# A change to a kernel

A Trainium2 kernel in raw Bass. Each change is traced through the code before it is run; then its result is given, and at the end why.

## The inputs

The reference program's inputs, by name, type and shape:

~~~text
x: float32 [16, 256, 512]
ctx_2048: float32 [16, 256, 512]
g_xattn: float32 [1]
g_ffn: float32 [1]
L0_xattn_time_decay: float32 [512]
L0_xattn_time_first: float32 [512]
L0_ffn_W1: float32 [2048, 512]
L0_ffn_W2: float32 [512, 2048]
L0_ffn_W3: float32 [2048, 512]
~~~

## The kernel

This version passes the check below. Parts that the changes do not touch are left out, as marked.

~~~python
from contextlib import ExitStack
import numpy as np
import concourse.bass as bass
from concourse import mybir
F32 = mybir.dt.float32
F16 = mybir.dt.float16
BF16 = mybir.dt.bfloat16
I32 = mybir.dt.int32
ALU = mybir.AluOpType
ACT = mybir.ActivationFunctionType
P = 128
B, T, D, H = 16, 256, 512, 2048
TOK = 512
NB = TOK // T
CHUNKS = B * T // TOK
RUNS = CHUNKS + 1
KT = D // P
SLOTS = H // P
LAG = 2
HBUF = 4
EPS = 1e-5
F16_MAX = 65504.0
RSQRT_MAGIC = float(0x5F3759DF)
NEWTON = 3
LN_STEPS = 2 + 3 * NEWTON
WP = 4
PW = H // WP
FLYS = (3, 2, 2, 3)
STAT_STEP = [(0, 1), (2, 0), (11, 1), (13, 0)]
FRONT1_END = 11
SPLIT_SLOT = {1: 6, 2: 7, 4: 8, 6: 9, 8: 10, 10: 11}
LO_ON_VECTOR = (2, 3, 4, 5, 7, 9, 11)
def flamingo_block(nc, x_in, v_in, tdf_in, gx_in, gf_in, w1_in, w3_in, w2_in, had_in, out):
    with ExitStack() as ctx:
        def sb(name, shape, dt):
            return ctx.enter_context(nc.sbuf_tensor(name, shape, dt))
        def ps(name, shape):
            return ctx.enter_context(nc.psum_tensor(name, shape, F32))
        def sem(name):
            return ctx.enter_context(nc.semaphore(name))
# ... lines 41 to 47 left out
        ea = sb("ea", [P, KT, TOK], F32)
        eb = sb("eb", [P, KT, TOK], F32)
# ... lines 50 to 65 left out
        had = sb("hadamard", [P, 2, P], F32)
        ones = sb("ones", [P, P], F32)
        cc = sb("cc", [P, 6, KT], F32)
        td, tf, exp_td, decay, bias_a, bias_b = (cc[:, i, :] for i in range(6))
        gt = sb("gt", [P, 4], F32)
        def last_pieces(w):
            return w[:, WP // 2:, :, :].rearrange("p a k n -> p (a k n)").bitcast(F32)
        raw = [x1[:, 1, :, :].rearrange("p k n -> p (k n)"), xn[:, 1, :],
               work[:, 0:4 * TOK], work[:, 4 * TOK:8 * TOK]]
        fw = [(last_pieces(w3h), last_pieces(w3l)), (last_pieces(w1h), last_pieces(w1l))]
        po = ps("po", [P, KT, TOK])
        pg = ps("pg", [P, TOK])
        pl = ps("pl", [P, TOK])
        pst = ps("pst", [P, 2, TOK])
# ... lines 80 to 83 left out
        out_stored = [sem("out_stored0"), sem("out_stored1")]
        ones_set, biases = sem("ones_set"), sem("biases")
        cst_exp, cst_tanh, cst_decay = sem("cst_exp"), sem("cst_tanh"), sem("cst_decay")
        had_mm = sem("had_mm")
        had_read = sem("had_read")
        fly_add, fly_sub = sem("fly_add"), sem("fly_sub")
        raw_hi, raw_clamped = sem("raw_hi"), sem("raw_clamped")
        raw_lo_vector, raw_lo_pool = sem("raw_lo_vector"), sem("raw_lo_pool")
        pair_sum, chan_sum = sem("pair_sum"), sem("chan_sum")
        stat = sem("stat")
        centred, squared, normed = sem("centred"), sem("squared"), sem("normed")
        newton = sem("newton")
        exp_a, exp_b = sem("exp_a"), sem("exp_b")
        weighed = sem("weighed")
        scan_b, scan_a = sem("scan_b"), sem("scan_a")
# ... lines 99 to 105 left out
        down_tail, tail_stored = sem("down_tail"), sem("tail_stored")
        def wait(eng, s, count):
            if not isinstance(count, int) or count > 0:
                eng.wait_ge(s, count)
        class Run:
            def __init__(self, r, par=0, turn=0):
                self.r, self.par, self.turn = r, par, turn
                self.half = isinstance(r, int) and r < 2
                self.cols = slice(r * T, r * T + T) if self.half else slice(0, TOK)
                self.n = T if self.half else TOK
                self.batches = (r,) if self.half else range(NB)
            def previous(self):
                return Run(0) if self.half else Run(self.r - 1, 1 - self.par)
            def tile(self, j):
                return self.r * SLOTS + (j + 1)
            def downs(self, j):
                if self.half and self.r == 0:
                    return j + 1
                return self.r * SLOTS + (j + 1 - LAG)
            def nth(self, k, of):
                return self.r * of + (k + 1)
        def run_loop(eng, body, last=RUNS - 1):
            with eng.Fori(0, (last - 2) // 2) as i:
                for k in range(2):
                    body(Run(i * 2 + (2 + k), 1 - k, i))
        def front_steps(run, j):
            if not run.half:
                ahead = Run(run.r + 1, 1 - run.par, run.turn)
                return [(ahead, j)]
            at, start, end = run.r * SLOTS + j, FRONT1_END + 1, 2 * SLOTS - 1
            return ([(Run(1), e) for e in range(SLOTS) if e * FRONT1_END // (SLOTS - 1) == at] +
                    [(Run(2, 1), e) for e in range(SLOTS)
                     if start + e * (end - start) // (SLOTS - 1) == at])
        pieces = [("w1", 0), ("w3", 0)] + [("w2", q) for q in range(KT)]
        pieces += [(w, p) for p in range(1, WP) for w in ("w1", "w3")]
        W2_0, LATE = 2, 2 + KT
        place = [2, 3] + [0, 1] * (len(pieces) // 2 - 1)
        loads = [place[:n + 1].count(place[n]) for n in range(len(pieces))]
        parts = {"w1": (w1h, w1l), "w3": (w3h, w3l), "w2": (w2h, w2l)}
        def wait_split(eng, n):
            on_vector = sum(m < n for m in LO_ON_VECTOR)
            wait(eng, raw_lo_vector, on_vector)
            wait(eng, raw_lo_pool, n - on_vector)
        def hi_of(n):
            return parts[pieces[n][0]][0][:, pieces[n][1], :, :].rearrange("p a b -> p (a b)")
        def lo_of(n):
            return parts[pieces[n][0]][1][:, pieces[n][1], :, :].rearrange("p a b -> p (a b)")
        def split_source(n):
            q = n - W2_0
            return fw[q % 2][FLYS[q] % 2] if pieces[n][0] == "w2" else raw[place[n]]
        def weights_lo(eng, n, done):
            eng.wait_ge(raw_clamped, n + 1)
            eng.tensor_tensor(lo_of(n), split_source(n), hi_of(n), ALU.subtract).then_inc(done, 1)
        def butterfly(eng, q, stage, op, half, done):
            if stage == 0:
                eng.wait_ge(had_read, KT * q + KT)
                if q >= 2:
                    wait_split(eng, W2_0 + q - 1)
            else:
                eng.wait_ge(fly_add, sum(FLYS[:q]) + stage)
                eng.wait_ge(fly_sub, sum(FLYS[:q]) + stage)
            src, dst = (fw[q % 2][(stage + i) % 2] for i in range(2))
            inner = P << (FLYS[q] - 1 - stage)
            a = src.rearrange("p (o h i) -> p o h i", h=2, i=inner)
            b = dst.rearrange("p (o h i) -> p o h i", h=2, i=inner)
            eng.tensor_tensor(b[:, :, half, :], a[:, :, 0, :], a[:, :, 1, :], op).then_inc(done, 1)
        block = ctx.enter_context(nc.Block())
        @block.sync
        def _(sp):
            raw_in = {"w1": w1_in, "w3": w3_in, "w2": w2_in}
            def load_weights(n):
                if W2_0 + 2 <= n < LATE + 2:
                    sp.wait_ge(had_mm, KT * (n - W2_0 - 1))
                elif n >= LATE + 2:
                    wait_split(sp, n - 1)
                w, p = pieces[n]
                sp.dma_start(raw[place[n]], raw_in[w][p]).then_inc(raw_loaded[place[n]], 16)
            def load_half(dst, src, half, loaded):
                cols = slice(half * T, half * T + T)
                sp.dma_start(dst[:, :, cols], src[0][:, :, cols]).then_inc(loaded[half], 16)
            def load(c):
                sp.wait_ge(x1_done, c * KT + KT)
                sp.dma_start(xin[:, :, :], x_in[c]).then_inc(x_loaded, 16)
                sp.wait_ge(num_done, c * KT + KT)
                sp.dma_start(v[:, :, :], v_in[c]).then_inc(v_loaded, 16)
            def store(c, par):
                sp.wait_ge(final, c * KT + KT)
                sp.dma_start(out[c], x1[:, par, :, :]).then_inc(out_stored[par], 16)
            def steady(run):
                store(run.r - 2, 1 - run.par)
                load(run.r + 1)
# ... lines 197 to 218 left out
            for d in range(KT):
                sp.wait_ge(final, CHUNKS * KT - KT + d + 1)
                sp.dma_start(out[CHUNKS - 1][:, d, :], x1[:, 1, d, :]).then_inc(tail_stored, 16)
            sp.wait_ge(out_stored[0], 16 * (CHUNKS // 2))
            sp.wait_ge(out_stored[1], 16 * (CHUNKS // 2 - 1))
            sp.wait_ge(tail_stored, 16 * KT)
        @block.tensor
        def _(pe):
            def statistic(run, k):
                bank = pst[:, k % 2, run.cols]
                if run.half:
                    if k == 0:
                        pe.wait_ge(x_half[run.r], 16)
                    elif k == 2:
                        pe.wait_ge(x1_done, run.nth(KT - 1, KT))
                    else:
                        pe.wait_ge(squared, run.nth(k // 2, 2))
                    src = (xin, eb, x1[:, 0, :, :], eb)[k][:, :, run.cols]
                    for t in range(KT):
                        mm = pe.matmul(bank, ones[:, :], src[:, t, :], start=(t == 0),
                                       stop=(t == KT - 1))
                    mm.then_inc(stat, 1)
                else:
                    pe.wait_ge(chan_sum, run.nth(k, 4) - 8)
                    if k % 2 == 0:
                        pe.wait_ge(centred, run.nth(k // 2, 2) - 1)
                    pe.matmul(bank, ones[:, :], psum2[:, 0, :], start=True, stop=True).then_inc(stat, 1)
            def hadamard(q, g):
                bits = KT - 1 if FLYS[q] == 2 else KT // 2
                n = W2_0 + q
                pe.wait_ge(raw_loaded[place[n]], 16 * loads[n])
                if True:
                    wait(pe, had_read, KT * (q - 1) + g + 1)
                    sources = [s for s in range(KT) if (s ^ g) & ~bits == 0]
                    for s in sources:
                        negated = bin(g & s & bits).count("1") % 2
                        mm = pe.matmul(po[:, g, :], had[:, negated, :],
                                       raw[place[n]][:, s * TOK:(s + 1) * TOK],
                                       start=(s == sources[0]), stop=(s == sources[-1]))
                    mm.then_inc(had_mm, 1)
            def up(run, j, wh, wl, bank, freed, done):
                wait(pe, freed, run.tile(j - 1))
                piece, col = j // (PW // P), j % (PW // P) * P
                for k in range(KT):
                    hi, lo = wh[:, piece, k, col:col + P], wl[:, piece, k, col:col + P]
                    nh, nl = xnh[run.par][:, k, run.cols], xnl[run.par][:, k, run.cols]
                    pe.matmul(bank[:, 0:run.n], hi, nh, start=(k == 0), stop=False)
                    pe.matmul(bank[:, 0:run.n], hi, nl, start=False, stop=False)
                    mm = pe.matmul(bank[:, 0:run.n], lo, nh, start=False, stop=(k == KT - 1))
                mm.then_inc(done, 1)
            def down_tile(run, j, d):
                b, first = j % HBUF, j == 0 and not (run.half and run.r == 1)
                acc, h, l = po[:, d, run.cols], hh[:, b, run.cols], hl[:, b, run.cols]
                pe.matmul(acc, w2h[:, d, j, :], h, start=first, stop=False, skip_group_check=True)
                pe.matmul(acc, w2h[:, d, j, :], l, start=False, stop=False, skip_group_check=True)
                return pe.matmul(acc, w2l[:, d, j, :], h, start=False, stop=(j == SLOTS - 1),
                                 skip_group_check=True)
            def down_product(run, j):
                pe.wait_ge(hid_hi, run.tile(j))
                pe.wait_ge(hid_lo, run.tile(j))
                for d in range(KT):
                    if j == 0 and not run.half:
                        pe.wait_ge(final, run.nth(d, KT) - 2 * KT)
                    mm = down_tile(run, j, d)
                mm.then_inc(down, 1)
            def ffn(run, front=True):
                pe.wait_ge(xn_hi, run.nth(0, 1))
                pe.wait_ge(xn_lo, run.nth(0, 1))
                for j in range(SLOTS):
                    steps = front_steps(run, j) if front else []
                    if run.half and run.r == 0:
                        if j % (PW // P) == 0:
                            wait_split(pe, LATE + 2 * (j * P // PW) if j else W2_0)
                        if j == LAG:
                            wait_split(pe, LATE)
                    up(run, j, w1h, w1l, pg, gated, gate)
                    for ahead, step in steps:
                        if (step, 0) in STAT_STEP:
                            statistic(ahead, STAT_STEP.index((step, 0)))
                    up(run, j, w3h, w3l, pl, hidden, lin)
                    for ahead, step in steps:
                        if (step, 1) in STAT_STEP:
                            statistic(ahead, STAT_STEP.index((step, 1)))
                    if j >= LAG:
                        down_product(run, j - LAG)
                    elif not run.half:
                        down_product(run.previous(), SLOTS - LAG + j)
            pe.wait_ge(ones_set, 1)
            statistic(Run(0), 0)
            statistic(Run(0), 1)
            pe.wait_ge(had_loaded, 16)
            for q in range(2):
                for g in range(KT):
                    hadamard(q, g)
# ... lines 313 to 325 left out
            for d in range(KT):
                for j in range(SLOTS - LAG, SLOTS):
                    pe.wait_ge(hid_hi, last.tile(j))
                    pe.wait_ge(hid_lo, last.tile(j))
                    mm = down_tile(last, j, d)
                mm.then_inc(down_tail, 1)
        @block.scalar
        def _(act):
            def squares(run, k):
                act.wait_ge(centred, run.nth(k, 2))
                act.activation(eb[:, :, run.cols], xc[:, :, run.cols], ACT.Square).then_inc(squared, 1)
            def exps(run, e, bias, done):
                act.wait_ge(normed, run.nth(0, 2))
                for k in range(KT):
                    act.activation(e[:, k, run.cols], xc[:, k, run.cols], ACT.Exp,
                                   bias=bias[:, k:k + 1]).then_inc(done, 1)
            def norm_hi(run):
                act.wait_ge(normed, run.nth(1, 2))
                if not run.half:
                    act.wait_ge(lin, run.tile(-1) - SLOTS)
                act.copy(xnh[run.par][:, :, run.cols], xc[:, :, run.cols]).then_inc(xn_hi, 1)
            def tanh(run, j):
                act.wait_ge(gate, run.tile(j))
                wait(act, gated, run.tile(j - 2))
                act.activation(th[:, j % 2, 0:run.n], pg[:, 0:run.n], ACT.Tanh,
                               scale=0.5).then_inc(tanhed, 1)
            def weights_hi(n):
                if pieces[n][0] == "w2":
                    flown = sum(FLYS[:n - W2_0 + 1])
                    act.wait_ge(fly_add, flown)
                    act.wait_ge(fly_sub, flown)
                else:
                    act.wait_ge(raw_loaded[place[n]], 16 * loads[n])
                if n == LATE + 2:
                    wait_split(act, LATE)
                act.copy(hi_of(n), split_source(n)).then_inc(raw_hi, 1)
            def read_hadamard(q):
                if q >= 2:
                    act.wait_ge(fly_add, sum(FLYS[:q - 1]))
                    act.wait_ge(fly_sub, sum(FLYS[:q - 1]))
                    if FLYS[q - 2] % 2 == 0:
                        wait_split(act, W2_0 + q - 1)
                for g in range(KT):
                    act.wait_ge(had_mm, KT * q + g + 1)
                    act.mul(fw[q % 2][0][:, g * TOK:(g + 1) * TOK], po[:, g, :],
                            float(0.5 / np.sqrt(H))).then_inc(had_read, 1)
            def front_step(run, step):
                if step == 0:
                    squares(run, 0)
                elif step == 3:
                    exps(run, ea, bias_a, exp_a)
                    exps(run, eb, bias_b, exp_b)
                elif step == 11:
                    squares(run, 1)
                elif step == 14:
                    norm_hi(run)
            def ffn(run, front=True):
                for j in range(SLOTS):
                    tanh(run, j)
                    if run.half and run.r == 0:
                        if j == 0:
                            weights_hi(LATE - 1)
                        if j in SPLIT_SLOT:
                            weights_hi(SPLIT_SLOT[j])
                    for ahead, step in front_steps(run, j) if front else []:
                        front_step(ahead, step)
            act.wait_ge(const_loaded, 48)
            act.activation(exp_td, td, ACT.Exp).then_inc(cst_exp, 1)
            act.activation(gt[:, 2:4], gt[:, 0:2], ACT.Tanh).then_inc(cst_tanh, 1)
            act.wait_ge(cst_exp, 1)
            act.activation(decay, exp_td, ACT.Exp, scale=-1.0).then_inc(cst_decay, 1)
            act.wait_ge(biases, 2)
# ... lines 398 to 416 left out
        def _(dve):
            def centre(run, k):
                dve.wait_ge(stat, run.nth(2 * k, 4))
                if k == 0:
                    wait(dve, xn_hi, run.r)
                    wait(dve, xn_lo, run.r)
                else:
                    dve.wait_ge(x1_done, run.nth(KT - 1, KT))
                src = (xin if k == 0 else x1[:, run.par, :, :])[:, :, run.cols]
                mean = pst[:, 0:1, run.cols].to_broadcast([P, KT, run.n])
                dve.tensor_tensor(xc[:, :, run.cols], src, mean, ALU.subtract).then_inc(centred, 1)
            def rsqrt(run, k):
                base = run.r * (2 * LN_STEPS)
                at = k * LN_STEPS
                ve, rs, nt = (buf[:, 0:run.n] for buf in (var_eps, rstd, newton_tmp))
                dve.wait_ge(stat, run.nth(2 * k + 1, 4))
                dve.tensor_scalar(ve, pst[:, 1, run.cols], EPS, None, ALU.add).then_inc(newton, 1)
                dve.wait_ge(newton, base + (at + 1))
                dve.tensor_scalar(rs.bitcast(I32), ve.bitcast(I32), -0.5, RSQRT_MAGIC,
                                  ALU.mult, ALU.add).then_inc(newton, 1)
                for s in range(NEWTON):
                    step = at + 2 + 3 * s
                    dve.wait_ge(newton, base + step)
                    dve.tensor_tensor(nt, rs, rs, ALU.mult).then_inc(newton, 1)
                    dve.wait_ge(newton, base + (step + 1))
                    dve.scalar_tensor_tensor(out=nt, in0=nt, scalar=-0.5, in1=ve,
                                             op0=ALU.mult, op1=ALU.mult).then_inc(newton, 1)
                    dve.wait_ge(newton, base + (step + 2))
                    dve.scalar_tensor_tensor(out=rs, in0=nt, scalar=1.5, in1=rs,
                                             op0=ALU.add, op1=ALU.mult).then_inc(newton, 1)
            def normalise(run, k):
                dve.wait_ge(newton, run.nth(k, 2) * LN_STEPS)
                dve.wait_ge(squared, run.nth(k, 2))
                scale = rstd[:, 0:run.n].unsqueeze(1).to_broadcast([P, KT, run.n])
                dve.tensor_tensor(xc[:, :, run.cols], xc[:, :, run.cols], scale,
                                  ALU.mult).then_inc(normed, 1)
            def weigh(run):
                if run.half:
                    dve.wait_ge(v_half[run.r], 16)
                else:
                    dve.wait_ge(v_loaded, run.r * 16 - 16)
                cols = run.cols
                dve.wait_ge(exp_b, run.nth(KT - 1, KT))
                dve.tensor_tensor(bv[:, :, cols], eb[:, :, cols], v[:, :, cols],
                                  ALU.mult).then_inc(weighed, 1)
                dve.wait_ge(exp_a, run.nth(KT - 1, KT))
                dve.tensor_tensor(v[:, :, cols], ea[:, :, cols], v[:, :, cols],
                                  ALU.mult).then_inc(weighed, 1)
            def scan(run, buf, done):
                dve.wait_ge(weighed, run.nth(1, 2))
                for k in range(KT):
                    for b in run.batches:
                        seq = buf[:, k, b * T:(b + 1) * T]
                        last = dve.tensor_tensor_scan(seq, decay[:, k:k + 1].to_broadcast([P, T]), seq,
                                                      0.0, ALU.mult, ALU.add)
                    last.then_inc(done, 1)
            def reciprocal(run, k):
                dve.wait_ge(den_done, run.nth(k, KT))
                dve.reciprocal(eb[:, k, run.cols], eb[:, k, run.cols]).then_inc(rec_done, 1)
            def residual(run, k):
                dve.wait_ge(y_done, run.nth(k, KT))
                if k == 0 and not run.half:
                    wait_split(dve, len(pieces))
                dve.scalar_tensor_tensor(out=x1[:, run.par, k, run.cols], in0=bv[:, k, run.cols],
                                         scalar=gt[:, 2:3], in1=xin[:, k, run.cols], op0=ALU.mult,
                                         op1=ALU.add).then_inc(x1_done, 1)
            def norm_lo(run):
                dve.wait_ge(xn_hi, run.nth(0, 1))
                dve.tensor_tensor(xnl[run.par][:, :, run.cols], xc[:, :, run.cols],
                                  xnh[run.par][:, :, run.cols], ALU.subtract).then_inc(xn_lo, 1)
            def gate_times(run, j):
                wait(dve, hidden, run.tile(j - 1))
                dve.wait_ge(tanhed, run.tile(j))
                dve.scalar_tensor_tensor(out=ug[:, 0:run.n], in0=th[:, j % 2, 0:run.n], scalar=1.0,
                                         in1=pg[:, 0:run.n], op0=ALU.add,
                                         op1=ALU.mult).then_inc(gated, 1)
            def times_lin(run, j):
                dve.wait_ge(lin, run.tile(j))
                dve.wait_ge(gated, run.tile(j))
                wait(dve, hid_lo, run.tile(j - 2))
                dve.tensor_tensor(hf[:, j % 2, run.cols], ug[:, 0:run.n], pl[:, 0:run.n],
                                  ALU.mult).then_inc(hidden, 1)
            def hidden_hi(run, j):
                if not run.half or j >= HBUF:
                    dve.wait_ge(down, run.downs(j - HBUF))
                dve.wait_ge(hidden, run.tile(j))
                dve.tensor_scalar(hh[:, j % HBUF, run.cols], hf[:, j % 2, run.cols], F16_MAX, -F16_MAX,
                                  ALU.min, ALU.max).then_inc(hid_hi, 1)
            def finish(c, par, d, done, count):
                dve.wait_ge(done, count)
                dve.scalar_tensor_tensor(out=x1[:, par, d, :], in0=po[:, d, :], scalar=gt[:, 3:4],
                                         in1=x1[:, par, d, :], op0=ALU.mult,
                                         op1=ALU.add).then_inc(final, 1)
            def clamp(n):
                dve.wait_ge(raw_hi, n + 1)
                dve.tensor_scalar(hi_of(n), hi_of(n), F16_MAX, -F16_MAX, ALU.min,
                                  ALU.max).then_inc(raw_clamped, 1)
            def sums(q, stage):
                butterfly(dve, q, stage, ALU.add, 0, fly_add)
            def front_step_early(run, step):
                if step == 3:
                    normalise(run, 0)
                if 7 <= step <= 10:
                    reciprocal(run, step - 7)
                if step == 14:
                    normalise(run, 1)
            def front_step_late(run, step):
                if step == 0:
                    centre(run, 0)
                elif step == 2:
                    rsqrt(run, 0)
                elif step == 4:
                    weigh(run)
                elif step == 5:
                    scan(run, ea, scan_b)
                elif step == 6:
                    scan(run, v, scan_a)
                    if not isinstance(run.r, int):
                        dve.wait_ge(out_stored[run.par], run.turn * 16 + 16)
                elif 7 <= step <= 10:
                    residual(run, step - 7)
                elif step == 11:
                    centre(run, 1)
                elif step == 13:
                    rsqrt(run, 1)
                elif step == 14:
                    norm_lo(run)
            def ffn(run, front=True):
                for j in range(SLOTS):
                    steps = front_steps(run, j) if front else []
                    if j == LAG and not run.half:
                        for d in range(KT):
                            finish(run.r - 2, 1 - run.par, d, down, run.downs(-1))
                    gate_times(run, j)
                    if j > 0:
                        hidden_hi(run, j - 1)
                    elif not run.half or run.r > 0:
                        hidden_hi(run.previous(), SLOTS - 1)
                    if run.half and run.r == 0 and j in SPLIT_SLOT:
                        clamp(SPLIT_SLOT[j])
                    for ahead, step in steps[:1]:
                        front_step_early(ahead, step)
                    times_lin(run, j)
                    if run.half and run.r == 0 and j == 0:
                        for stage in range(FLYS[-1]):
                            sums(KT - 1, stage)
                        clamp(LATE - 1)
                        weights_lo(dve, LATE - 1, raw_lo_vector)
                    for ahead, step in steps[:1]:
                        front_step_late(ahead, step)
                    for ahead, step in steps[1:]:
                        front_step_early(ahead, step)
                        front_step_late(ahead, step)
                    if run.half and run.r == 0 and SPLIT_SLOT.get(j) in LO_ON_VECTOR:
                        weights_lo(dve, SPLIT_SLOT[j], raw_lo_vector)
            dve.memset(ones[:, :], 1.0 / D).then_inc(ones_set, 1)
            dve.wait_ge(const_loaded, 48)
            dve.tensor_scalar(bias_a, tf, -1.0, 0.0, ALU.mult, ALU.min).then_inc(biases, 1)
            dve.tensor_scalar(bias_b, tf, 0.0, None, ALU.min).then_inc(biases, 1)
            dve.wait_ge(cst_tanh, 1)
            dve.wait_ge(cst_decay, 1)
            a = Run(0)
            centre(a, 0)
            clamp(0)
            rsqrt(a, 0)
            normalise(a, 0)
            clamp(1)
            sums(0, 0)
            weigh(a)
            scan(a, ea, scan_b)
            scan(a, v, scan_a)
# ... lines 588 to 590 left out
            for k in range(KT):
                residual(a, k)
            sums(0, 2)
            centre(a, 1)
            sums(1, 0)
            sums(1, 1)
            rsqrt(a, 1)
            normalise(a, 1)
            clamp(2)
            norm_lo(a)
            weights_lo(dve, 2, raw_lo_vector)
            sums(2, 0)
            clamp(3)
            weights_lo(dve, 3, raw_lo_vector)
            sums(2, 1)
            clamp(4)
            weights_lo(dve, 4, raw_lo_vector)
            ffn(a)
            ffn(Run(1))
            run_loop(dve, ffn)
            last = Run(RUNS - 1, 1)
# ... lines 612 to 616 left out
        def _(pool):
            def channel_sum(run, k):
                if k == 0:
                    pool.wait_ge(x_loaded, run.r * 16 - 16)
                elif k == 2:
                    pool.wait_ge(x1_done, run.nth(KT - 1, KT))
                else:
                    pool.wait_ge(squared, run.nth(k // 2, 2))
                pool.wait_ge(stat, run.nth(k, 4) - 1)
                src = (xin[:, :, :], eb[:, :, :], x1[:, run.par, :, :], eb[:, :, :])[k]
                pool.tensor_tensor(psum2[:, :, :], src[:, 0:2, :], src[:, 2:4, :],
                                   ALU.add).then_inc(pair_sum, 1)
                pool.wait_ge(pair_sum, run.nth(k, 4) - 8)
                pool.tensor_tensor(psum2[:, 0, :], psum2[:, 0, :], psum2[:, 1, :],
                                   ALU.add).then_inc(chan_sum, 1)
            def add_state(run, k, term, state, scanned, done):
                pool.wait_ge(scanned, run.nth(k, KT))
                t = term[:, k, run.cols].rearrange("p (b t) -> p b t", t=T)
                s = state[:, k, run.cols].rearrange("p (b t) -> p b t", t=T)
                pool.tensor_tensor(t[:, :, 1:T], t[:, :, 1:T], s[:, :, 0:T - 1], ALU.add)
                pool.tensor_tensor(t[:, :, 0:1], t[:, :, 0:1], s[:, :, 0:1],
                                   ALU.add).then_inc(done, 1)
            def quotient(run, k):
                pool.wait_ge(rec_done, run.nth(k, KT))
                pool.wait_ge(num_done, run.nth(k, KT))
                pool.tensor_tensor(bv[:, k, run.cols], bv[:, k, run.cols], eb[:, k, run.cols],
                                   ALU.mult).then_inc(y_done, 1)
            def hidden_lo(run, j):
                if not run.half or j >= HBUF:
                    pool.wait_ge(down, run.downs(j - HBUF))
                pool.wait_ge(hid_hi, run.tile(j))
                pool.tensor_tensor(hl[:, j % HBUF, run.cols], hf[:, j % 2, run.cols],
                                   hh[:, j % HBUF, run.cols], ALU.subtract).then_inc(hid_lo, 1)
            def differences(q, stage):
                butterfly(pool, q, stage, ALU.subtract, 1, fly_sub)
            def front_step(run, step):
                if step == 0 and not run.half:
                    channel_sum(run, 0)
                elif step == 1 and not run.half:
                    channel_sum(run, 1)
                elif step == 6:
                    for k in range(KT):
                        add_state(run, k, eb, ea, scan_b, den_done)
                elif step == 7:
                    for k in range(KT):
                        add_state(run, k, bv, v, scan_a, num_done)
                    quotient(run, 0)
                elif 8 <= step <= 10:
                    quotient(run, step - 7)
                    if step == 10 and not run.half:
                        channel_sum(run, 2)
                elif step == 12 and not run.half:
                    channel_sum(run, 3)
            def ffn(run, front=True):
                for j in range(SLOTS):
                    if run.half and run.r == 0 and j == 0:
                        for stage in range(FLYS[-1]):
                            differences(KT - 1, stage)
                    for ahead, step in front_steps(run, j) if front else []:
                        front_step(ahead, step)
                    if run.half and run.r == 0 and j in SPLIT_SLOT and SPLIT_SLOT[j] not in LO_ON_VECTOR:
                        weights_lo(pool, SPLIT_SLOT[j], raw_lo_pool)
                    if j > 0:
                        hidden_lo(run, j - 1)
                    elif not run.half or run.r > 0:
                        hidden_lo(run.previous(), SLOTS - 1)
            a = Run(0)
            weights_lo(pool, 0, raw_lo_pool)
            weights_lo(pool, 1, raw_lo_pool)
            differences(0, 0)
            for k in range(KT):
                add_state(a, k, eb, ea, scan_b, den_done)
# ... lines 689 to 703 left out
def kernel(x, ctx_2048, g_xattn, g_ffn, L0_xattn_time_decay, L0_xattn_time_first,
# ... lines 705 to 707 left out
    def chunked(a):
        return np.ascontiguousarray(
            np.asarray(a).reshape(CHUNKS, TOK, KT, P).transpose(0, 3, 2, 1))
    def up_layout(w):
        return np.ascontiguousarray(
            np.asarray(w).reshape(WP, PW, KT, P).transpose(0, 3, 2, 1).reshape(WP, P, KT * PW))
# ... lines 714 to 716 left out
    had = np.ones((1, 1), np.float32)
    while had.shape[0] < P:
        had = np.block([[had, had], [had, -had]])
# ... lines 720 to 726 left out
    args = [nc.dram_tensor(name, a.shape, F32, kind="ExternalInput").ap() for name, a in arrays.items()]
    out = nc.dram_tensor("out_t", (CHUNKS, P, KT, TOK), F32, kind="ExternalOutput").ap()
# ... lines 729 to 732 left out
~~~

## The check

Each version is built for the chip and then run in the instruction-level simulator with its race detector on. The run must end, and the outputs must be finite and agree with the reference within bounds. A version can fail by a data race, a semaphore race, a deadlock, NaN or inf, wrong values, a read of memory that it has not written, or a refusal by the build. The simulator fills memory that was never written with NaN and refuses most reads of bytes that still belong to an earlier tile.

## Change 1, to the kernel above

~~~diff
--- before.py
+++ after.py
@@ -22,12 +22,14 @@
 F16_MAX = 65504.0
 RSQRT_MAGIC = float(0x5F3759DF)
 NEWTON = 3
+NEWTON_A = 2
 LN_STEPS = 2 + 3 * NEWTON
 WP = 4
 PW = H // WP
 FLYS = (3, 2, 2, 3)
 STAT_STEP = [(0, 1), (2, 0), (11, 1), (13, 0)]
-FRONT1_END = 11
+FRONT1_AT = (0, 0, 1, 2, 4, 4, 5, 5, 6, 7, 7, 9, 9, 10, 11, 11)
+FRONT2_AT = (12, 13, 14, 15, 17, 18, 19, 20, 21, 22, 23, 25, 26, 28, 29, 31)
 SPLIT_SLOT = {1: 6, 2: 7, 4: 8, 6: 9, 8: 10, 10: 11}
 LO_ON_VECTOR = (2, 3, 4, 5, 7, 9, 11)
 def flamingo_block(nc, x_in, v_in, tdf_in, gx_in, gf_in, w1_in, w3_in, w2_in, had_in, out):
@@ -132,10 +134,9 @@
             if not run.half:
                 ahead = Run(run.r + 1, 1 - run.par, run.turn)
                 return [(ahead, j)]
-            at, start, end = run.r * SLOTS + j, FRONT1_END + 1, 2 * SLOTS - 1
-            return ([(Run(1), e) for e in range(SLOTS) if e * FRONT1_END // (SLOTS - 1) == at] +
-                    [(Run(2, 1), e) for e in range(SLOTS)
-                     if start + e * (end - start) // (SLOTS - 1) == at])
+            at = run.r * SLOTS + j
+            return ([(Run(1), step) for step in range(SLOTS) if FRONT1_AT[step] == at] +
+                    [(Run(2, 1), step) for step in range(SLOTS) if FRONT2_AT[step] == at])
         pieces = [("w1", 0), ("w3", 0)] + [("w2", q) for q in range(KT)]
         pieces += [(w, p) for p in range(1, WP) for w in ("w1", "w3")]
         W2_0, LATE = 2, 2 + KT
@@ -281,6 +282,10 @@
                         pe.wait_ge(final, run.nth(d, KT) - 2 * KT)
                     mm = down_tile(run, j, d)
                 mm.then_inc(down, 1)
+            def statistics(steps, place):
+                for ahead, step in steps:
+                    if (step, place) in STAT_STEP:
+                        statistic(ahead, STAT_STEP.index((step, place)))
             def ffn(run, front=True):
                 pe.wait_ge(xn_hi, run.nth(0, 1))
                 pe.wait_ge(xn_lo, run.nth(0, 1))
@@ -292,17 +297,18 @@
                         if j == LAG:
                             wait_split(pe, LATE)
                     up(run, j, w1h, w1l, pg, gated, gate)
-                    for ahead, step in steps:
-                        if (step, 0) in STAT_STEP:
-                            statistic(ahead, STAT_STEP.index((step, 0)))
+                    if not run.half:
+                        statistics(steps, 0)
                     up(run, j, w3h, w3l, pl, hidden, lin)
-                    for ahead, step in steps:
-                        if (step, 1) in STAT_STEP:
-                            statistic(ahead, STAT_STEP.index((step, 1)))
+                    if not run.half:
+                        statistics(steps, 1)
                     if j >= LAG:
                         down_product(run, j - LAG)
                     elif not run.half:
                         down_product(run.previous(), SLOTS - LAG + j)
+                    if run.half:
+                        statistics(steps, 0)
+                        statistics(steps, 1)
             pe.wait_ge(ones_set, 1)
             statistic(Run(0), 0)
             statistic(Run(0), 1)
@@ -372,9 +378,6 @@
             def front_step(run, step):
                 if step == 0:
                     squares(run, 0)
-                elif step == 3:
-                    exps(run, ea, bias_a, exp_a)
-                    exps(run, eb, bias_b, exp_b)
                 elif step == 11:
                     squares(run, 1)
                 elif step == 14:
@@ -382,13 +385,22 @@
             def ffn(run, front=True):
                 for j in range(SLOTS):
                     tanh(run, j)
+                    for ahead, step in front_steps(run, j) if front else []:
+                        front_step(ahead, step)
+                        if step == 3 and not run.half:
+                            exps(ahead, eb, bias_b, exp_b)
+                            exps(ahead, ea, bias_a, exp_a)
+                        elif step == 4 and run.half:
+                            exps(ahead, ea, bias_a, exp_a)
+                    if run.half and j > 0:
+                        for ahead, step in front_steps(run, j - 1):
+                            if step == 3:
+                                exps(ahead, eb, bias_b, exp_b)
                     if run.half and run.r == 0:
                         if j == 0:
                             weights_hi(LATE - 1)
                         if j in SPLIT_SLOT:
                             weights_hi(SPLIT_SLOT[j])
-                    for ahead, step in front_steps(run, j) if front else []:
-                        front_step(ahead, step)
             act.wait_ge(const_loaded, 48)
             act.activation(exp_td, td, ACT.Exp).then_inc(cst_exp, 1)
             act.activation(gt[:, 2:4], gt[:, 0:2], ACT.Tanh).then_inc(cst_tanh, 1)
@@ -425,16 +437,17 @@
                 src = (xin if k == 0 else x1[:, run.par, :, :])[:, :, run.cols]
                 mean = pst[:, 0:1, run.cols].to_broadcast([P, KT, run.n])
                 dve.tensor_tensor(xc[:, :, run.cols], src, mean, ALU.subtract).then_inc(centred, 1)
-            def rsqrt(run, k):
+            def rsqrt(run, k, steps):
                 base = run.r * (2 * LN_STEPS)
                 at = k * LN_STEPS
                 ve, rs, nt = (buf[:, 0:run.n] for buf in (var_eps, rstd, newton_tmp))
-                dve.wait_ge(stat, run.nth(2 * k + 1, 4))
-                dve.tensor_scalar(ve, pst[:, 1, run.cols], EPS, None, ALU.add).then_inc(newton, 1)
-                dve.wait_ge(newton, base + (at + 1))
-                dve.tensor_scalar(rs.bitcast(I32), ve.bitcast(I32), -0.5, RSQRT_MAGIC,
-                                  ALU.mult, ALU.add).then_inc(newton, 1)
-                for s in range(NEWTON):
+                if 0 in steps:
+                    dve.wait_ge(stat, run.nth(2 * k + 1, 4))
+                    dve.tensor_scalar(ve, pst[:, 1, run.cols], EPS, None, ALU.add).then_inc(newton, 1)
+                    dve.wait_ge(newton, base + (at + 1))
+                    dve.tensor_scalar(rs.bitcast(I32), ve.bitcast(I32), -0.5, RSQRT_MAGIC,
+                                      ALU.mult, ALU.add).then_inc(newton, 1)
+                for s in steps:
                     step = at + 2 + 3 * s
                     dve.wait_ge(newton, base + step)
                     dve.tensor_tensor(nt, rs, rs, ALU.mult).then_inc(newton, 1)
@@ -513,34 +526,38 @@
                                   ALU.max).then_inc(raw_clamped, 1)
             def sums(q, stage):
                 butterfly(dve, q, stage, ALU.add, 0, fly_add)
-            def front_step_early(run, step):
-                if step == 3:
-                    normalise(run, 0)
-                if 7 <= step <= 10:
-                    reciprocal(run, step - 7)
-                if step == 14:
-                    normalise(run, 1)
-            def front_step_late(run, step):
-                if step == 0:
-                    centre(run, 0)
-                elif step == 2:
-                    rsqrt(run, 0)
-                elif step == 4:
-                    weigh(run)
-                elif step == 5:
-                    scan(run, ea, scan_b)
-                elif step == 6:
-                    scan(run, v, scan_a)
-                    if not isinstance(run.r, int):
-                        dve.wait_ge(out_stored[run.par], run.turn * 16 + 16)
-                elif 7 <= step <= 10:
-                    residual(run, step - 7)
-                elif step == 11:
-                    centre(run, 1)
-                elif step == 13:
-                    rsqrt(run, 1)
-                elif step == 14:
-                    norm_lo(run)
+            def front_step(run, step, early, late, first_newton):
+                if early:
+                    if step == 3:
+                        rsqrt(run, 0, range(first_newton, NEWTON))
+                        normalise(run, 0)
+                    elif 7 <= step <= 10:
+                        reciprocal(run, step - 7)
+                    elif step == 14:
+                        rsqrt(run, 1, range(first_newton, NEWTON))
+                        normalise(run, 1)
+                if late:
+                    if step == 0:
+                        centre(run, 0)
+                    elif step == 2:
+                        rsqrt(run, 0, range(first_newton))
+                    elif step == 4:
+                        weigh(run)
+                    elif step == 5:
+                        scan(run, ea, scan_b)
+                    elif step == 6:
+                        scan(run, v, scan_a)
+                        if not isinstance(run.r, int):
+                            dve.wait_ge(out_stored[run.par], run.turn * 16 + 16)
+                    elif 9 <= step <= 10:
+                        residual(run, 2 * step - 18)
+                        residual(run, 2 * step - 17)
+                    elif step == 11:
+                        centre(run, 1)
+                    elif step == 13:
+                        rsqrt(run, 1, range(first_newton))
+                    elif step == 14:
+                        norm_lo(run)
             def ffn(run, front=True):
                 for j in range(SLOTS):
                     steps = front_steps(run, j) if front else []
@@ -552,21 +569,22 @@
                         hidden_hi(run, j - 1)
                     elif not run.half or run.r > 0:
                         hidden_hi(run.previous(), SLOTS - 1)
-                    if run.half and run.r == 0 and j in SPLIT_SLOT:
-                        clamp(SPLIT_SLOT[j])
-                    for ahead, step in steps[:1]:
-                        front_step_early(ahead, step)
+                    if not run.half:
+                        for ahead, step in steps:
+                            front_step(ahead, step, True, False, NEWTON)
                     times_lin(run, j)
+                    for ahead, step in steps:
+                        if run.half:
+                            front_step(ahead, step, True, True, NEWTON_A)
+                        else:
+                            front_step(ahead, step, False, True, NEWTON)
                     if run.half and run.r == 0 and j == 0:
                         for stage in range(FLYS[-1]):
                             sums(KT - 1, stage)
                         clamp(LATE - 1)
                         weights_lo(dve, LATE - 1, raw_lo_vector)
-                    for ahead, step in steps[:1]:
-                        front_step_late(ahead, step)
-                    for ahead, step in steps[1:]:
-                        front_step_early(ahead, step)
-                        front_step_late(ahead, step)
+                    if run.half and run.r == 0 and j in SPLIT_SLOT:
+                        clamp(SPLIT_SLOT[j])
                     if run.half and run.r == 0 and SPLIT_SLOT.get(j) in LO_ON_VECTOR:
                         weights_lo(dve, SPLIT_SLOT[j], raw_lo_vector)
             dve.memset(ones[:, :], 1.0 / D).then_inc(ones_set, 1)
@@ -578,7 +596,7 @@
             a = Run(0)
             centre(a, 0)
             clamp(0)
-            rsqrt(a, 0)
+            rsqrt(a, 0, range(NEWTON))
             normalise(a, 0)
             clamp(1)
             sums(0, 0)
@@ -594,15 +612,18 @@
             centre(a, 1)
             sums(1, 0)
             sums(1, 1)
-            rsqrt(a, 1)
+            rsqrt(a, 1, range(NEWTON))
             normalise(a, 1)
             clamp(2)
             norm_lo(a)
+            if FLYS[1] > 2:
+                sums(1, 2)
             weights_lo(dve, 2, raw_lo_vector)
             sums(2, 0)
             clamp(3)
             weights_lo(dve, 3, raw_lo_vector)
-            sums(2, 1)
+            for stage in range(1, FLYS[2]):
+                sums(2, stage)
             clamp(4)
             weights_lo(dve, 4, raw_lo_vector)
             ffn(a)
@@ -650,9 +671,7 @@
             def differences(q, stage):
                 butterfly(pool, q, stage, ALU.subtract, 1, fly_sub)
             def front_step(run, step):
-                if step == 0 and not run.half:
-                    channel_sum(run, 0)
-                elif step == 1 and not run.half:
+                if step == 1 and not run.half:
                     channel_sum(run, 1)
                 elif step == 6:
                     for k in range(KT):
@@ -667,19 +686,31 @@
                         channel_sum(run, 2)
                 elif step == 12 and not run.half:
                     channel_sum(run, 3)
+            def last_lo(run, j):
+                if j > 0:
+                    hidden_lo(run, j - 1)
+                elif not run.half or run.r > 0:
+                    hidden_lo(run.previous(), SLOTS - 1)
             def ffn(run, front=True):
                 for j in range(SLOTS):
-                    if run.half and run.r == 0 and j == 0:
-                        for stage in range(FLYS[-1]):
-                            differences(KT - 1, stage)
-                    for ahead, step in front_steps(run, j) if front else []:
-                        front_step(ahead, step)
-                    if run.half and run.r == 0 and j in SPLIT_SLOT and SPLIT_SLOT[j] not in LO_ON_VECTOR:
-                        weights_lo(pool, SPLIT_SLOT[j], raw_lo_pool)
-                    if j > 0:
-                        hidden_lo(run, j - 1)
-                    elif not run.half or run.r > 0:
-                        hidden_lo(run.previous(), SLOTS - 1)
+                    if run.half:
+                        last_lo(run, j)
+                        if run.r == 0 and j == 0:
+                            for stage in range(FLYS[-1]):
+                                differences(KT - 1, stage)
+                        for ahead, step in front_steps(run, j):
+                            front_step(ahead, step)
+                        for ahead, step in front_steps(run, j + 1):
+                            if step == 0 and not ahead.half:
+                                channel_sum(ahead, 0)
+                        if run.r == 0 and j in SPLIT_SLOT and SPLIT_SLOT[j] not in LO_ON_VECTOR:
+                            weights_lo(pool, SPLIT_SLOT[j], raw_lo_pool)
+                    else:
+                        for ahead, step in front_steps(run, j) if front else []:
+                            if step == 0:
+                                channel_sum(ahead, 0)
+                            front_step(ahead, step)
+                        last_lo(run, j)
             a = Run(0)
             weights_lo(pool, 0, raw_lo_pool)
             weights_lo(pool, 1, raw_lo_pool)
~~~

### Trace

1. The hunks, in order.
   - Constants: `NEWTON_A = 2`. `FRONT1_AT` and `FRONT2_AT` replace the formula that places front steps of Run(1) and Run(2) in slots.
   - `front_steps`: the half case looks up `at = run.r * SLOTS + j` in the two tuples.
   - Tensor queue: in half runs the statistics (`pst`, sem `stat`) move behind `down_product`.
   - Scalar queue: `exps` leaves `front_step`. The loop run issues both, half runs issue ea at step 4 and eb one slot after step 3. Front work now precedes `weights_hi`.
   - Vector queue: `rsqrt` takes a range of Newton steps. `front_step` has early and late parts, residuals go in pairs at steps 9 and 10, and `clamp` moves later.
   - Vector prologue: stage loops over `FLYS`.
   - Pool queue: in half runs `hidden_lo` comes first and `channel_sum(…, 0)` moves one slot earlier.

2. The tables by hand. Run(1): slot 0 has steps 0,1; slot 1 has 2; slot 2 has 3; slot 4 has 4,5; slot 5 has 6,7; slot 6 has 8; slot 7 has 9,10; slot 9 has 11,12; slot 10 has 13; slot 11 has 14,15. Run(2): steps 0..3 at 12, 13, 14, 15; step 4 at 17, 5 at 18, 9 at 22, 14 at 29, 15 at 31. Slots 3, 8, 16, 24, 27 and 30 are empty. Each tuple has 16 entries, so every step appears once in `front_steps`.

3. Newton split. Does the count still meet `normalise`, which waits `run.nth(k, 2) * LN_STEPS`? `range(2)` gives 2 + 6 = 8 increments, and `range(2, 3)` gives 3 more, total 11. The s=2 wait is `base + at + 8`, exactly what stands. `0 in range(2, 3)` is false, so the seed is not redone. With first_newton = NEWTON, `range(3, 3)` is empty and all 11 come at step 2. No other run's `rsqrt` lies between steps 2 and 3, so `var_eps` and `rstd` survive. Closed.

4. Tensor queue in half runs. Could a statistic behind `down_product(run, j - LAG)` form a cycle? At j=9 that product needs hid_hi and hid_lo of tile 7. They come from `hidden_hi(run, 7)` and `hidden_lo(run, 7)` in slot 8 of the Vector and Pool queues, ahead of the slot 9 front work. Statistic 2 then waits x1_done 8, given by residual(3) in slot 7. The vector `centre(run, 1)` waits stat 7 after `times_lin(9)`, whose product precedes it on the Tensor queue. No cycle.

5. Residual pairs. Step 9 of Run(1) issues reciprocal(2), then residuals 0 and 1, which need y_done 5 and 6; quotients 0 and 1 are Pool work of slots 5 and 6. Step 10 issues reciprocal(3), then residuals 2 and 3, needing quotients 2 and 3 in Pool slot 7. Those need rec_done 7 and 8, both issued before the residuals that wait. For the loop run, residual(3) at step 10 follows reciprocal(3) on the early side. It holds.

6. Pool's early `channel_sum(ahead, 0)`. For Run(2), step 0 is at 12, so it is issued at j=11 of run 0. It waits x_loaded 16 and stat `nth(0,4) - 1` = 8. Statistic 3 of Run(1), in slot 10, brings stat to 8. The write to `psum2` is the first one there, so it has nothing to be ordered after, and the x load can follow x1_done 8 (the sync lines that issue it are left out). At j=15 the lookups are 16 and 32, both without a step 0, so there is no duplicate.

7. Split weights. `clamp(7)` at slot 2 waits raw_hi 8; the scalar queue issues `weights_hi(7)` in slot 2 after `tanh(2)`, with no exps in its way. Tensor at j=4 waits for pieces 6 and 7, from slots 1 and 2. With `FLYS` = (3, 2, 2, 3), `FLYS[1] > 2` is false and `range(1, 2)` gives only stage 1, so the prologue is the old one.

8. The exps of Run(1). Step 3 is at slot 2. At j=3, `front_steps(run, j - 1)` finds it and issues four exps on eb: `exp_b` goes 4 to 8. At j=4, step 4 gives the ea exps: `exp_a` 8. `weigh(Run(1))` waits for 8 and 8. The eb overwrite follows normed 3, itself behind the stat that read eb. Closed.

9. The same for Run(2). Who issues its eb exps? Step 3 is at slot 15, which is run 0, j=15.
   - At j=15 of run 0, `step == 3 and not run.half` is false because run 0 is half. The second loop looks at `front_steps(run, 14)`, which holds step 2 only.
   - The next slot is j=0 of run 1. The guard `if run.half and j > 0:` is false there, so `front_steps(run, -1)`, which would give at = 15 and find the step, is never evaluated.
   - At j=1 of run 1, `front_steps(run, 0)` is at = 16, which is empty.
   No printed line issues `exps(Run(2), eb, bias_b, exp_b)`.

10. Could a left-out scalar line do it? Those lines are unchanged by the diff. Before the change, the step 3 branch of `front_step` issued these exps for Run(2) at slot 15. An extra copy in the left-out part would have given a count beyond the one `nth` uses, so the printed calls are the ones that count.

11. The consequence. On the Vector queue, run 1 j=1 (at = 17) calls `weigh(Run(2))`. It reaches `dve.wait_ge(exp_b, run.nth(KT - 1, KT))` = 2·4 + 4 = 12. Run(0) and Run(1) give 8, so the wait stands at 8 of 12.

12. Can a later run's exps release it? The next exp_b increments belong to Run(3), issued by the scalar queue inside the dynamic loop after run 1. The scalar queue passes j=1 of run 1 and issues the ea exps (exp_a 12). `tanh` of j=2 waits gate 19, whose `up` waits gated 18; the blocked Vector queue did that before `weigh`, so tanh(2) can run. `tanh` of j=3 waits gate 20, and `up` for it needs gated 19, which `gate_times` of j=2 would give behind `weigh`. The scalar queue stops at j=3, far from Run(3). Tensor stops on gated, and Pool on hid_hi. The cycle is closed on every schedule.

13. A fault before slot 17? The eb squares of Run(2) follow centred 5, behind stat 8; `xc` in `centre` waits xn_hi 2 and xn_lo 2; bank 0 of `pst` is rewritten only after centred 4. None of the examined accesses is left unordered up to the stop.

14. Weighing. The missing exp_b increments of Run(2) are certain on every schedule, because a slot-to-slot hand-over crosses from run 0 to run 1 and the `j > 0` guard drops it. The other moves hold where examined. The forecast is a hang with Vector waiting for exp_b 12 in slot 1 of run 1.

Verdict before the run: it deadlocks (chance of passing: 2 in 100).

### Result

The version deadlocked.

~~~text
DeadlockException: Deadlock detected!
simulate(): machine quiescent with 54 timeline(s) still parked — deadlock:
  core 0 I-1013: parked on SemWait { wait: SyncWait { sync_type: semaphore, id: 150, ant_name: Some("gated"), wait_mode: sem_ge_imm, wait_value: Some(19), wait_reg: None }, receive_overhead_ns: 29 }
  core 0 I-1031: parked on DeviceAcq
~~~

## Trying a fix

Steps 9, 11 and 12 found it: `gated` 19 is Tensor's `up` wait in slot 3 of run 1, behind Vector's `weigh` at `exp_b` 12. The message, cut after two of 54 timelines, never shows `exp_b`. The `j > 0` guard must admit slot 0.

~~~diff
--- before.py
+++ after.py
@@ -393,5 +393,5 @@
                         elif step == 4 and run.half:
                             exps(ahead, ea, bias_a, exp_a)
-                    if run.half and j > 0:
+                    if run.half:
                         for ahead, step in front_steps(run, j - 1):
                             if step == 3:
~~~

In run 1, j=0 now looks up at = 15 and issues four eb exps of Run(2), so `exp_b` reaches 12 before the `weigh` at 17. They wait for normed 5, which Vector gives in slot 15, so no new cycle appears. In run 0, j=0 looks up at = -1, which neither tuple holds, so nothing is issued twice. The remaining risk is a race after slot 17 that the stop hid, likely in left-out loads or buffers; the printed waits examined there hold. Chance of passing: 88 in 100.

The patched version passed the check.

The run ends with all checks met, so the dropped increments were the fault and none of the moves hid a second one there; the patched version was not run on a chip. The patch cures the fault and gives up nothing: the eb exponentials keep their one-slot delay. "must admit slot 0" is too strong: by the printed code, placing step 3 in slot 16 in `FRONT2_AT` would also serve.

## Why change 1 failed

The deciding rule comes from the code: a wait cannot end when the increments that it needs are never issued, or are issued only behind it, as those of `Run(3)` would be. The Trainium skill's page on debugging hangs lists unsatisfiable semaphore waits as a cause, so a chip would hang too (not run).

Before the change the formula also put step 3 of `Run(2)` in slot 15, but `front_step` issued both sets of exponentials in that same slot, so none of them was handed over the border between two runs.

The trace in hindsight. The forecast was right. Step 9 decided it, and steps 11 and 12 carried it to the wait that the message prints. Step 10 rested partly on inference about left-out scalar lines, and step 11's count for `Run(0)` relies on its unprinted prologue; the deadlock and the pass of the patched version agree with both. The deadlock left steps 3 to 6 open for slots beyond the stop; the patched version ran through them and passed. The trace named no second fault, and none showed.

To carry over. When a table-driven schedule issues part of a step one slot late through `j - 1`, check each table entry that falls in the last slot of a run: a `j > 0` guard drops it, and the waits on its semaphore then lack those increments.
